# First version of a fused layer in raw Bass: layer norm, polar weights, a chunk-parallel normalised recurrence with a convergence test, and the cos/sin feed-forward branch

A Trainium2 kernel in raw Bass, reviewed for correctness before it was run.

## The reference

~~~python
import numpy as np
import jax
import jax.numpy as jnp
def _softmax(x, axis=-1):
    return jax.nn.softmax(x, axis=axis)
def _gelu(x):
    return jax.nn.gelu(x, approximate=True)
def _silu(x):
    return jax.nn.silu(x)
def _sigmoid(x):
    return jax.nn.sigmoid(x)
def _layernorm(x, axis=-1, eps=1e-05):
    m = jnp.mean(x, axis=axis, keepdims=True)
    v = jnp.var(x, axis=axis, keepdims=True)
    return (x - m) / jnp.sqrt(v + eps)
def _scatter_add(tgt, idx, src, axis=0):
    return tgt.at[idx].add(src)
def _segment_sum(src, seg, n):
    return jax.ops.segment_sum(src, seg, n)
kernel_name = 'mk_prb_d1_jaxref_r8_68d156'
def setup_inputs(seed: int=0):
    np.random.seed(seed)
    _w = jnp.asarray
    def _L0_attn_setup():
        import jax, jax.numpy as jnp
        import numpy as np
        EPS = 1e-06
        def rms(z):
            return z / jnp.sqrt(jnp.mean(z * z, axis=-1, keepdims=True) + EPS)
        def polar_orthogonal(W, iters=12):
            X = W / (jnp.linalg.norm(W) + 1e-08)
            def body(X, _):
                Xn = 1.5 * X - 0.5 * (X @ X.T @ X)
                return (Xn, None)
            X, _ = jax.lax.scan(body, X, None, length=iters)
            return X
        def _reference_tuple_inner(x, Wq, Wv, Wc, identity, W_lh, W_rh):
            B, T, C = x.shape
            O_lh = polar_orthogonal(W_lh)
            O_rh = polar_orthogonal(W_rh)
            q = jnp.einsum('btc,dc->btd', x, Wq)
            v = jnp.einsum('btc,dc->btd', x, Wv)
            def step(h, q_t):
                h_new = rms(h @ O_lh.T + q_t @ O_rh.T)
                return (h_new, h_new)
            h0 = jnp.broadcast_to(identity, (B, C))
            _, qs = jax.lax.scan(step, h0, jnp.swapaxes(q, 0, 1))
            qs = jnp.swapaxes(qs, 0, 1)
            Y = jnp.einsum('btc,dc->btd', qs * v, Wc)
            return (Y, qs)
        key = jax.random.key(seed)
        ks = jax.random.split(key, 8)
        B, T, C = (4, 512, 128)
        s = 1.0 / np.sqrt(C)
        x = jax.random.normal(ks[0], (B, T, C), dtype=jnp.float32)
        Wq = jax.random.normal(ks[1], (C, C), dtype=jnp.float32) * s
        Wv = jax.random.normal(ks[2], (C, C), dtype=jnp.float32) * s
        Wc = jax.random.normal(ks[3], (C, C), dtype=jnp.float32) * s
        identity = jax.random.uniform(ks[4], (C,), dtype=jnp.float32)
        W_lh = jax.random.normal(ks[5], (C, C), dtype=jnp.float32) * s
        W_rh = jax.random.normal(ks[6], (C, C), dtype=jnp.float32) * s
        return {'x': x, 'Wq': Wq, 'Wv': Wv, 'Wc': Wc, 'identity': identity, 'W_lh': W_lh, 'W_rh': W_rh}
    _L0_attn_in = _L0_attn_setup()
    def _L0_ffn_setup():
        import jax, jax.numpy as jnp
        import numpy as np
        INPUT_SIZE = 128
        OUTPUT_SIZE = 128
        key = jax.random.key(seed)
        kx, kt, kp, ktn, kpn = jax.random.split(key, 5)
        x = jax.random.normal(kx, (8, 256, INPUT_SIZE), dtype=jnp.float32)
        theta = jax.random.normal(kt, (INPUT_SIZE, OUTPUT_SIZE), dtype=jnp.float32) * 0.02
        phi = jax.random.normal(kp, (INPUT_SIZE, OUTPUT_SIZE), dtype=jnp.float32) * 0.02
        theta_noise = jax.random.normal(ktn, (INPUT_SIZE, OUTPUT_SIZE), dtype=jnp.float32) * 0.01
        phi_noise = jax.random.normal(kpn, (INPUT_SIZE, OUTPUT_SIZE), dtype=jnp.float32) * 0.01
        return {'x': x, 'theta': theta, 'phi': phi, 'theta_noise': theta_noise, 'phi_noise': phi_noise}
    _L0_ffn_in = _L0_ffn_setup()
    _d = {'L0_attn_x': _L0_attn_in['x'], 'L0_attn_Wq': _L0_attn_in['Wq'], 'L0_attn_Wv': _L0_attn_in['Wv'], 'L0_attn_Wc': _L0_attn_in['Wc'], 'L0_attn_identity': _L0_attn_in['identity'], 'L0_attn_W_lh': _L0_attn_in['W_lh'], 'L0_attn_W_rh': _L0_attn_in['W_rh'], 'L0_ffn_theta': _L0_ffn_in['theta'], 'L0_ffn_phi': _L0_ffn_in['phi'], 'L0_ffn_theta_noise': _L0_ffn_in['theta_noise'], 'L0_ffn_phi_noise': _L0_ffn_in['phi_noise']}
    _x0 = _d['L0_attn_x']
    _d['L0_attn_x'] = jax.random.normal(jax.random.fold_in(jax.random.key(seed), 1), (8, 512, 128), dtype=_x0.dtype)
    del _x0
    return _d
def reference(L0_attn_x, L0_attn_Wq, L0_attn_Wv, L0_attn_Wc, L0_attn_identity, L0_attn_W_lh, L0_attn_W_rh, L0_ffn_theta, L0_ffn_phi, L0_ffn_theta_noise, L0_ffn_phi_noise):
    def _L0_attn_ref(x, Wq, Wv, Wc, identity, W_lh, W_rh):
        import jax, jax.numpy as jnp
        import numpy as np
        EPS = 1e-06
        def rms(z):
            return z / jnp.sqrt(jnp.mean(z * z, axis=-1, keepdims=True) + EPS)
        def polar_orthogonal(W, iters=12):
            X = W / (jnp.linalg.norm(W) + 1e-08)
            def body(X, _):
                Xn = 1.5 * X - 0.5 * (X @ X.T @ X)
                return (Xn, None)
            X, _ = jax.lax.scan(body, X, None, length=iters)
            return X
        def _reference_tuple_inner(x, Wq, Wv, Wc, identity, W_lh, W_rh):
            B, T, C = x.shape
            O_lh = polar_orthogonal(W_lh)
            O_rh = polar_orthogonal(W_rh)
            q = jnp.einsum('btc,dc->btd', x, Wq)
            v = jnp.einsum('btc,dc->btd', x, Wv)
            def step(h, q_t):
                h_new = rms(h @ O_lh.T + q_t @ O_rh.T)
                return (h_new, h_new)
            h0 = jnp.broadcast_to(identity, (B, C))
            _, qs = jax.lax.scan(step, h0, jnp.swapaxes(q, 0, 1))
            qs = jnp.swapaxes(qs, 0, 1)
            Y = jnp.einsum('btc,dc->btd', qs * v, Wc)
            return (Y, qs)
        return _reference_tuple_inner(x, Wq, Wv, Wc, identity, W_lh, W_rh)[0]
    def _L0_ffn_ref(x, theta, phi, theta_noise, phi_noise):
        import jax, jax.numpy as jnp
        import numpy as np
        INPUT_SIZE = 128
        OUTPUT_SIZE = 128
        real = jnp.einsum('bti,io->bto', x, jnp.cos(theta + theta_noise))
        imag = jnp.einsum('bti,io->bto', x, jnp.sin(phi + phi_noise))
        return jnp.sqrt(real * real + imag * imag)
    x = L0_attn_x
    xn = _layernorm(x, axis=-1)
    x = x + _L0_attn_ref(xn, L0_attn_Wq, L0_attn_Wv, L0_attn_Wc, L0_attn_identity, L0_attn_W_lh, L0_attn_W_rh) + _L0_ffn_ref(xn, L0_ffn_theta, L0_ffn_phi, L0_ffn_theta_noise, L0_ffn_phi_noise)
    return x
_drawn_inputs = setup_inputs
def setup_inputs(seed=0):
    import zlib
    import numpy as np
    out = dict(_drawn_inputs(seed))
    spreads = {}
    factors = {'L0_attn_identity': 4.661, 'L0_ffn_theta': 8.0, 'L0_ffn_theta_noise': 8.0}
    for name, (base, spread) in spreads.items():
        noise = np.random.default_rng([zlib.crc32(name.encode()), seed]).standard_normal(out[name].shape)
        drawn = base * np.exp(spread * noise) if base else spread * noise
        out[name] = jnp.asarray(drawn.astype(out[name].dtype))
    for name, factor in factors.items():
        out[name] = (out[name] * factor).astype(out[name].dtype)
    return out
~~~

## The kernel

A first version; none has passed the check yet.

The kernel computes the whole layer in one launch. It orthogonalises the two recurrence weights with twelve Newton-Schulz steps, normalises and transposes x, and adds the magnitude of the cos and sin projections to the residual. It cuts the 512-step recurrence into 32 chunks of 16 steps per batch row, runs all chunks side by side from guessed start states, and hands chunk-end states on between passes. After four passes it compares chunk-end states, stores the result, and runs the remaining passes and a second store only if they still move. The square-root normalisation is deferred by carrying unnormalised states `WT` with their scale `RT`.

~~~python
from contextlib import ExitStack
import math
import concourse.bass as bass
from concourse import mybir
ALU = mybir.AluOpType
ACT = mybir.ActivationFunctionType
F32 = mybir.dt.float32
I32 = mybir.dt.int32
AX = mybir.AxisListType
LN_EPS = 1e-5
RMS_EPS = 1e-6
NORM_EPS = 1e-8
POLAR_ITERS = 12
STEPS = 16
WARM = 4
TOL = 4e-6
TWO_PI_A = 6.28125
TWO_PI_B = 0.0019350051879882812
TWO_PI_C = 2.0 * math.pi - TWO_PI_A - TWO_PI_B
ROUND = 12582912.0
SIN_MAX = 3.1415925
def bass_layer(nc, x, Wq, Wv, Wc, identity, W_lh, W_rh, theta, phi, theta_noise, phi_noise, out):
    B, T, C = x.shape
    P = C
    NCHUNK = T // STEPS
    GROUPS = B * NCHUNK // P
    GB = B // GROUPS
    TILES = GROUPS * STEPS
    GW = GROUPS * P
    assert P == 128 and GROUPS == 2 and GB * NCHUNK == P
    BANK = 512
    ctx = ExitStack()
    with ctx:
        def sb(name, shape, dt=F32):
            return ctx.enter_context(nc.sbuf_tensor(name, shape, dt))
        def sem(name):
            return ctx.enter_context(nc.semaphore(name))
        bank = [ctx.enter_context(nc.psum_tensor(f"bank{i}", [P, BANK], F32)) for i in range(8)]
        X = sb("X", [P, GROUPS, STEPS, C])
        XN = sb("XN", [P, GROUPS, STEPS, C])
        XNT = sb("XNT", [P, STEPS * GW])
        UT = sb("UT", [P, STEPS * GW])
        VT = sb("VT", [P, STEPS * GW])
        WT = sb("WT", [P, STEPS * GW])
        RT = sb("RT", [P, STEPS * GW])
        OUT = sb("OUT", [P, GROUPS, STEPS, C])
        EDGE = [sb(f"EDGE{g}", [P, GB, NCHUNK + 1]) for g in range(GROUPS)]
        EDGE_RI = [sb(f"EDGE_RI{g}", [P, GB, NCHUNK + 1]) for g in range(GROUPS)]
        START = [sb(f"START{g}", [P, P]) for g in range(GROUPS)]
        SQ = [sb(f"SQ{g}", [P, P]) for g in range(GROUPS)]
        MIX = [sb(f"MIX{g}", [P, P]) for g in range(GROUPS)]
        Q = [sb(f"Q{g}", [1, P]) for g in range(GROUPS)]
        MV = sb("MV", [P, TILES, 2])
        STATS = sb("STATS", [P, TILES, 6])
        RSTD = sb("RSTD", [P, TILES])
        SD = sb("SD", [P, TILES])
        WQ = sb("WQ", [P, P])
        WV = sb("WV", [P, P])
        WC = sb("WC", [P, P])
        WVT = sb("WVT", [P, P])
        WCT = sb("WCT", [P, P])
        MT = sb("MT", [P, P])
        WP = [sb(f"WP{m}", [P, P]) for m in range(2)]
        PX = [sb(f"PX{m}", [P, P]) for m in range(2)]
        PXT = [sb(f"PXT{m}", [P, P]) for m in range(2)]
        PP = [sb(f"PP{m}", [P, P]) for m in range(2)]
        SSW = sb("SSW", [P, 2])
        NRM = sb("NRM", [P, 2])
        NRE = sb("NRE", [P, 2])
        NRI = sb("NRI", [P, 2])
        H0 = sb("H0", [P, 1])
        IDENT = sb("IDENT", [P, P])
        IDENT15 = sb("IDENT15", [P, P])
        MEAN = sb("MEAN", [P, P])
        ONES = sb("ONES", [P, P])
        ONE_ROW = sb("ONE_ROW", [1, P])
        EPS_ROW = sb("EPS_ROW", [1, P])
        EPS_LN = sb("EPS_LN", [P, 1])
        ANG = sb("ANG", [P, 2, P])
        NOISE = sb("NOISE", [P, 2, P])
        TURN = sb("TURN", [P, 2, P])
        CS = sb("CS", [P, 2 * P])
        FSQ = sb("FSQ", [P, 2, BANK])
        FS = sb("FS", [P, 2, 2, P])
        FR = sb("FR", [P, 2, 2, P])
        RINV = sb("RINV", [P, TILES])
        DIFF = [sb(f"DIFF{g}", [P, P]) for g in range(GROUPS)]
        SAME = sb("SAME", [P, GROUPS])
        SAMES = sb("SAMES", [1, GROUPS])
        FLAG = sb("FLAG", [1, 2], I32)
        x_view = x.rearrange("(g b) (k j) c -> g (b k) j c", g=GROUPS, j=STEPS)
        out_view = out.rearrange("(g b) (k j) c -> g (b k) j c", g=GROUPS, j=STEPS)
        XQ = 4
        QS = STEPS // XQ
        names = """w_loaded h0_loaded ang_loaded consts_ready ident_ready
            polar_ss polar_tot polar_nrm polar_inv polar_nre polar_x0 w_transposed wt_copied
            gram_done pp_done next_done px_copied pxt_copied
            stats_done mv_done sd_done rstd_done xn_done xt_done xt_copied mt_done mt_copied
            u_done u_copied v_done v_copied ang_sum turn_a turn_b turn_c turn_d turn_e cs_done
            ffn_done ffn_sq ffn_sum ffn_root xf_done
            edge_init start_saved pv_done rt_done rinv_done y_done out_done
            same_e same_d same_q same_done same_tot flag_ready stored edge_same""".split()
        S = {n: sem(n) for n in names}
        x_loaded = [sem(f"x_loaded{q}") for q in range(XQ)]
        w_ready = [sem(f"w_ready{g}") for g in range(GROUPS)]
        y_ready = [sem(f"y_ready{g}") for g in range(GROUPS)]
        m_ready = [sem(f"m_ready{g}") for g in range(GROUPS)]
        sq_ready = [sem(f"sq_ready{g}") for g in range(GROUPS)]
        q_ready = [sem(f"q_ready{g}") for g in range(GROUPS)]
        s_ready = [sem(f"s_ready{g}") for g in range(GROUPS)]
        r_ready = [sem(f"r_ready{g}") for g in range(GROUPS)]
        ri_ready = [sem(f"ri_ready{g}") for g in range(GROUPS)]
        Y = [bank[0], bank[1]]
        SUM = [bank[2], bank[3]]
        FILL = bank[4:8]
        GRAM = [bank[0], bank[1]]
        NEXT = [bank[2], bank[3]]
        NEXTT = [bank[4], bank[5]]
        PRE = [bank[6], bank[7]]
        def cols(j, g):
            return bass.ds(j * GW + g * P, P)
        def edge_new(buf):
            return buf[:, :, 1:NCHUNK + 1]
        def edge_old(buf):
            return buf[:, :, 0:NCHUNK]
        def split(ap):
            return ap.rearrange("p (b k) -> p b k", b=GB)
        def state(j, g):
            return edge_new(EDGE[g]) if j is LAST else WT[:, cols(j, g)]
        LAST = "last"
        block = ctx.enter_context(nc.Block())
        @block.sync
        def _(sp):
            for src, dst in ((W_lh, WP[0]), (W_rh, WP[1]), (Wq, WQ), (Wv, WV), (Wc, WC)):
                sp.dma_start(dst[:, :], src).then_inc(S["w_loaded"], 16)
            for q in range(XQ):
                for g in range(GROUPS):
                    sp.dma_start(X[:, g, q * QS:(q + 1) * QS, :],
                                 x_view[g, :, q * QS:(q + 1) * QS, :]).then_inc(x_loaded[q], 16)
            def store(t):
                for j in range(QS, STEPS + 1, QS):
                    sp.wait_ge(S["out_done"], t * TILES + j * GROUPS)
                    for g in range(GROUPS):
                        sp.dma_start(out_view[g, :, j - QS:j, :],
                                     OUT[:, g, j - QS:j, :]).then_inc(S["stored"], 16)
                sp.wait_ge(S["stored"], 16 * (t + 1) * XQ * GROUPS)
            store(0)
            sp.wait_ge(S["flag_ready"], 1)
            more = sp.value_load(FLAG[0:1, 0:1], min_val=0, max_val=1)
            with sp.If(more > 0):
                store(1)
            sp.end_ifs()
        @block.gpsimd
        def _(pool):
            pool.memset(IDENT[:, :], 0.0).then_inc(S["ident_ready"], 1)
            pool.wait_ge(S["ident_ready"], 1)
            pool.affine_select(out=IDENT[:, :], in_=IDENT[:, :], compare_op=ALU.not_equal, fill=1.0, base=0,
                               pattern=[[-1, P]], channel_multiplier=1).then_inc(S["ident_ready"], 1)
            def pass_pool(p):
                for g in range(GROUPS):
                    pool.wait_ge(ri_ready[g], p + 1)
                    pool.tensor_tensor(split(START[g][:, :]), edge_new(EDGE[g]), edge_new(EDGE_RI[g]),
                                       ALU.mult).then_inc(S["start_saved"], 1)
                for j in range(STEPS - 1):
                    for g in range(GROUPS):
                        pool.wait_ge(r_ready[g], p * STEPS + j + 1)
                        pool.tensor_tensor(Q[g][:, :], RT[0:1, cols(j, g)], RT[0:1, cols(j, g)],
                                           ALU.mult).then_inc(q_ready[g], 1)
            pool.wait_ge(S["edge_init"], 5)
            with pool.Fori(0, WARM) as p:
                pass_pool(p)
            pool.wait_ge(S["flag_ready"], 1)
            more = pool.value_load(FLAG[0:1, 0:1], min_val=0, max_val=1)
            with pool.If(more > 0):
                with pool.Fori(WARM, NCHUNK) as p:
                    pass_pool(p)
            pool.end_ifs()
        @block.scalar
        def _(act):
            for src, dst in ((theta, ANG[:, 0, :]), (phi, ANG[:, 1, :]),
                             (theta_noise, NOISE[:, 0, :]), (phi_noise, NOISE[:, 1, :])):
                act.dma_start(dst, src).then_inc(S["ang_loaded"], 16)
            act.dma_start(H0[:, :], identity.rearrange("(c a) -> c a", a=1)).then_inc(S["h0_loaded"], 16)
            act.wait_ge(S["turn_e"], 1)
            act.activation(CS[:, :], ANG[:, :, :].rearrange("p a n -> p (a n)"), ACT.Sin).then_inc(S["cs_done"], 1)
            act.wait_ge(S["polar_tot"], 1)
            act.activation(NRM[:, :], PRE[0][:, 0:2], ACT.Sqrt).then_inc(S["polar_nrm"], 1)
            def polar(it):
                for m in range(2):
                    act.wait_ge(S["next_done"], it * 4 + 2 * m + 2)
                    act.copy(PX[m][:, :], NEXT[m][:, 0:P]).then_inc(S["px_copied"], 1)
            with act.Fori(0, POLAR_ITERS) as it:
                polar(it)
            for q in range(XQ):
                act.wait_ge(S["mv_done"], (q + 1) * QS * GROUPS)
                sl = slice(q * QS * GROUPS, (q + 1) * QS * GROUPS)
                act.activation(SD[:, sl], MV[:, sl, 1:2].rearrange("p t o -> p (t o)"), ACT.Sqrt,
                               bias=EPS_LN[:, :]).then_inc(S["sd_done"], 1)
            for i in range(TILES // 4):
                act.wait_ge(S["xt_done"], i + 1)
                act.copy(XNT[:, i * BANK:(i + 1) * BANK], PRE[i % 2][:, :]).then_inc(S["xt_copied"], 1)
            for i in range(TILES // 4):
                act.wait_ge(S["u_done"], i + 1)
                act.copy(UT[:, i * BANK:(i + 1) * BANK], FILL[i % 2][:, :]).then_inc(S["u_copied"], 1)
                act.wait_ge(S["v_done"], i + 1)
                act.copy(VT[:, i * BANK:(i + 1) * BANK], FILL[2 + i % 2][:, :]).then_inc(S["v_copied"], 1)
            for i in range(TILES // 2):
                act.wait_ge(S["ffn_done"], i + 1)
                if i >= 2:
                    act.wait_ge(S["ffn_sum"], i - 1)
                act.activation(FSQ[:, i % 2, :], FILL[i % 2][:, :], ACT.Square).then_inc(S["ffn_sq"], 1)
                act.wait_ge(S["ffn_sum"], i + 1)
                if i >= 2:
                    act.wait_ge(S["xf_done"], i - 1)
                act.activation(FR[:, i % 2], FS[:, i % 2], ACT.Sqrt).then_inc(S["ffn_root"], 1)
            def pass_act(p):
                for j in range(STEPS):
                    n = p * STEPS + j
                    for g in range(GROUPS):
                        w = edge_new(EDGE[g]) if j == STEPS - 1 else split(WT[:, cols(j, g)])
                        act.wait_ge(w_ready[g], n + 1)
                        act.activation(split(SQ[g][:, :]), w, ACT.Square).then_inc(sq_ready[g], 1)
                        act.wait_ge(s_ready[g], n + 1)
                        act.activation(RT[:, cols(j, g)], SUM[g][:, 0:P], ACT.Sqrt).then_inc(r_ready[g], 1)
            with act.Fori(0, WARM) as p:
                pass_act(p)
            act.wait_ge(S["flag_ready"], 1)
            more = act.value_load(FLAG[0:1, 0:1], min_val=0, max_val=1)
            with act.If(more > 0):
                with act.Fori(WARM, NCHUNK) as p:
                    pass_act(p)
            act.end_ifs()
        @block.vector
        def _(dve):
            dve.memset(ONES[:, :], 1.0).then_inc(S["consts_ready"], 1)
            dve.memset(MEAN[:, :], 1.0 / C).then_inc(S["consts_ready"], 1)
            dve.memset(ONE_ROW[:, :], 1.0).then_inc(S["consts_ready"], 1)
            dve.memset(EPS_ROW[:, :], RMS_EPS).then_inc(S["consts_ready"], 1)
            dve.memset(EPS_LN[:, :], LN_EPS).then_inc(S["consts_ready"], 1)
            for g in range(GROUPS):
                dve.memset(EDGE[g][:, :, :], 0.0).then_inc(S["edge_init"], 1)
                dve.memset(EDGE_RI[g][:, :, :], 1.0).then_inc(S["edge_init"], 1)
            dve.wait_ge(S["w_loaded"], 5 * 16)
            for m in range(2):
                dve.tensor_tensor_reduce(out=PP[m][:, :], in0=WP[m][:, :], in1=WP[m][:, :], scale=1.0, scalar=0.0,
                                         op0=ALU.mult, op1=ALU.add,
                                         accum_out=SSW[:, m:m + 1]).then_inc(S["polar_ss"], 1)
            dve.wait_ge(S["ident_ready"], 2)
            dve.tensor_scalar(IDENT15[:, :], IDENT[:, :], 1.5, None, ALU.mult).then_inc(S["consts_ready"], 1)
            dve.wait_ge(S["h0_loaded"], 16)
            dve.wait_ge(S["edge_init"], 4)
            for g in range(GROUPS):
                dve.tensor_scalar(EDGE[g][:, :, 0:1], EDGE[g][:, :, 0:1], H0[:, 0:1], None,
                                  ALU.add).then_inc(S["edge_same"], 1)
            dve.wait_ge(S["edge_same"], GROUPS)
            dve.sem_inc(S["edge_init"], 1)
            for g in range(GROUPS):
                dve.sem_inc(ri_ready[g], 1)
            dve.wait_ge(S["ang_loaded"], 4 * 16)
            dve.tensor_tensor(ANG[:, :, :], ANG[:, :, :], NOISE[:, :, :], ALU.add).then_inc(S["ang_sum"], 1)
            dve.wait_ge(S["ang_sum"], 1)
            dve.tensor_scalar(ANG[:, 0, :], ANG[:, 0, :], math.pi / 2, None, ALU.add).then_inc(S["ang_sum"], 1)
            dve.wait_ge(S["ang_sum"], 2)
            dve.tensor_scalar(TURN[:, :, :], ANG[:, :, :], 0.5 / math.pi, ROUND, ALU.mult,
                              ALU.add).then_inc(S["turn_a"], 1)
            dve.wait_ge(S["turn_a"], 1)
            dve.tensor_scalar(TURN[:, :, :], TURN[:, :, :], ROUND, None, ALU.subtract).then_inc(S["turn_b"], 1)
            dve.wait_ge(S["turn_b"], 1)
            for n, part in enumerate((TWO_PI_A, TWO_PI_B, TWO_PI_C)):
                dve.scalar_tensor_tensor(out=ANG[:, :, :], in0=TURN[:, :, :], scalar=-part, in1=ANG[:, :, :],
                                         op0=ALU.mult, op1=ALU.add).then_inc(S["turn_c"], 1)
                dve.wait_ge(S["turn_c"], n + 1)
            dve.tensor_scalar(ANG[:, :, :], ANG[:, :, :], SIN_MAX, -SIN_MAX, ALU.min,
                              ALU.max).then_inc(S["turn_e"], 1)
            dve.wait_ge(S["polar_nrm"], 1)
            dve.tensor_scalar(NRE[:, :], NRM[:, :], NORM_EPS, None, ALU.add).then_inc(S["polar_nre"], 1)
            dve.wait_ge(S["polar_nre"], 1)
            dve.reciprocal(NRI[:, :], NRE[:, :]).then_inc(S["polar_inv"], 1)
            dve.wait_ge(S["polar_inv"], 1)
            dve.wait_ge(S["w_transposed"], 1)
            for m in range(2):
                dve.tensor_scalar(PX[m][:, :], WP[m][:, :], NRI[:, m:m + 1], None,
                                  ALU.mult).then_inc(S["polar_x0"], 1)
                dve.tensor_scalar(PXT[m][:, :], PRE[1][:, m * P:(m + 1) * P], NRI[:, m:m + 1], None,
                                  ALU.mult).then_inc(S["polar_x0"], 1)
            dve.tensor_copy(WVT[:, :], PRE[1][:, 2 * P:3 * P]).then_inc(S["wt_copied"], 1)
            dve.tensor_copy(WCT[:, :], PRE[1][:, 3 * P:4 * P]).then_inc(S["wt_copied"], 1)
            with dve.Fori(0, POLAR_ITERS) as it:
                for m in range(2):
                    dve.wait_ge(S["gram_done"], it * 2 + m + 1)
                    dve.scalar_tensor_tensor(out=PP[m][:, :], in0=GRAM[m][:, 0:P], scalar=-0.5,
                                             in1=IDENT15[:, :], op0=ALU.mult, op1=ALU.add).then_inc(S["pp_done"], 1)
                for m in range(2):
                    dve.wait_ge(S["next_done"], it * 4 + 2 * m + 2)
                    dve.tensor_copy(PXT[m][:, :], NEXTT[m][:, 0:P]).then_inc(S["pxt_copied"], 1)
            for q in range(XQ):
                dve.wait_ge(x_loaded[q], 16 * GROUPS)
                tiles = [(j, g) for j in range(q * QS, (q + 1) * QS) for g in range(GROUPS)]
                for j, g in tiles:
                    t = j * GROUPS + g
                    dve.bn_stats(STATS[:, t, :], X[:, g, j, :]).then_inc(S["stats_done"], 1)
                for j, g in tiles:
                    t = j * GROUPS + g
                    dve.wait_ge(S["stats_done"], t + 1)
                    dve.bn_aggr(MV[:, t, :], STATS[:, t, :]).then_inc(S["mv_done"], 1)
                n = len(tiles)
                dve.wait_ge(S["sd_done"], q + 1)
                dve.reciprocal(RSTD[:, q * n:(q + 1) * n], SD[:, q * n:(q + 1) * n]).then_inc(S["rstd_done"], 1)
                dve.wait_ge(S["rstd_done"], q + 1)
                for j, g in tiles:
                    t = j * GROUPS + g
                    dve.tensor_scalar(XN[:, g, j, :], X[:, g, j, :], MV[:, t, 0:1], RSTD[:, t:t + 1],
                                      ALU.subtract, ALU.mult).then_inc(S["xn_done"], 1)
            dve.wait_ge(S["mt_done"], 1)
            dve.tensor_copy(MT[:, :], GRAM[0][:, 0:P]).then_inc(S["mt_copied"], 1)
            for i in range(TILES // 2):
                dve.wait_ge(S["ffn_sq"], i + 1)
                if i >= 2:
                    dve.wait_ge(S["ffn_root"], i - 1)
                sq = FSQ[:, i % 2, :].rearrange("p (t a c) -> p t a c", t=2, a=2)
                dve.tensor_tensor(FS[:, i % 2], sq[:, :, 0, :], sq[:, :, 1, :], ALU.add).then_inc(S["ffn_sum"], 1)
                dve.wait_ge(S["ffn_root"], i + 1)
                dve.tensor_tensor(XN[:, :, i, :], X[:, :, i, :], FR[:, i % 2], ALU.add).then_inc(S["xf_done"], 1)
            def pass_dve(p):
                for j in range(STEPS):
                    n = p * STEPS + j
                    for g in range(GROUPS):
                        if j == 0:
                            dve.wait_ge(y_ready[g], n + 1)
                            dve.tensor_tensor(split(MIX[g][:, :]), split(Y[g][:, 0:P]), edge_old(EDGE_RI[g]),
                                              ALU.mult).then_inc(m_ready[g], 1)
                            dve.wait_ge(m_ready[g], n + 1)
                            dve.tensor_tensor(WT[:, cols(j, g)], MIX[g][:, :], UT[:, cols(j, g)],
                                              ALU.add).then_inc(w_ready[g], 1)
                            continue
                        dve.wait_ge(r_ready[g], n)
                        dve.tensor_tensor(MIX[g][:, :], UT[:, cols(j, g)], RT[:, cols(j - 1, g)],
                                          ALU.mult).then_inc(m_ready[g], 1)
                        dve.wait_ge(y_ready[g], n + 1)
                        dve.wait_ge(m_ready[g], n + 1)
                        if j == STEPS - 1:
                            dve.wait_ge(S["start_saved"], (p + 1) * GROUPS)
                            dve.tensor_tensor(edge_new(EDGE[g]), split(MIX[g][:, :]), split(Y[g][:, 0:P]),
                                              ALU.add).then_inc(w_ready[g], 1)
                        else:
                            dve.tensor_tensor(WT[:, cols(j, g)], MIX[g][:, :], Y[g][:, 0:P],
                                              ALU.add).then_inc(w_ready[g], 1)
                for g in range(GROUPS):
                    dve.wait_ge(r_ready[g], p * STEPS + STEPS)
                    dve.reciprocal(edge_new(EDGE_RI[g]), split(RT[:, cols(STEPS - 1, g)])).then_inc(ri_ready[g], 1)
            def tail_dve(t):
                dst = PV
                for j in range(STEPS - 1):
                    dve.tensor_tensor(dst[:, j * GW:(j + 1) * GW], VT[:, j * GW:(j + 1) * GW],
                                      WT[:, j * GW:(j + 1) * GW], ALU.mult).then_inc(S["pv_done"], 1)
                for g in range(GROUPS):
                    dve.tensor_tensor(split(dst[:, cols(STEPS - 1, g)]), split(VT[:, cols(STEPS - 1, g)]),
                                      edge_new(EDGE[g]), ALU.mult).then_inc(S["pv_done"], 1)
                dve.wait_ge(S["rt_done"], t + 1)
                dve.reciprocal(RINV[:, :], SUM[0][:, 0:TILES]).then_inc(S["rinv_done"], 1)
                dve.wait_ge(S["rinv_done"], t + 1)
                if t:
                    dve.wait_ge(S["stored"], 16 * XQ * GROUPS)
                for i in range(TILES):
                    j, g = divmod(i, GROUPS)
                    dve.wait_ge(S["y_done"], t * TILES + i + 1)
                    dve.scalar_tensor_tensor(out=OUT[:, g, j, :], in0=FILL[i % 4][:, 0:P], scalar=RINV[:, i:i + 1],
                                             in1=XN[:, g, j, :], op0=ALU.mult,
                                             op1=ALU.add).then_inc(S["out_done"], 1)
            PV = XNT
            dve.wait_ge(S["u_copied"], TILES // 4)
            dve.wait_ge(S["v_copied"], TILES // 4)
            with dve.Fori(0, WARM) as p:
                pass_dve(p)
            for g in range(GROUPS):
                dve.wait_ge(ri_ready[g], WARM + 1)
                dve.tensor_tensor(split(DIFF[g][:, :]), edge_new(EDGE[g]), edge_new(EDGE_RI[g]),
                                  ALU.mult).then_inc(S["same_e"], 1)
            for g in range(GROUPS):
                dve.wait_ge(S["same_e"], g + 1)
                dve.tensor_tensor(DIFF[g][:, :], DIFF[g][:, :], START[g][:, :], ALU.subtract).then_inc(S["same_d"], 1)
            for g in range(GROUPS):
                dve.wait_ge(S["same_d"], g + 1)
                dve.tensor_tensor(DIFF[g][:, :], DIFF[g][:, :], DIFF[g][:, :], ALU.mult).then_inc(S["same_q"], 1)
            for g in range(GROUPS):
                dve.wait_ge(S["same_q"], g + 1)
                dve.tensor_scalar(DIFF[g][:, :], DIFF[g][:, :], TOL * TOL, None, ALU.is_le, ALU.add,
                                  accum_out=SAME[:, g:g + 1]).then_inc(S["same_done"], 1)
            dve.wait_ge(S["same_tot"], 1)
            dve.tensor_copy(SAMES[:, :], SUM[1][0:1, 0:GROUPS]).then_inc(S["same_e"], 1)
            dve.wait_ge(S["same_e"], GROUPS + 1)
            dve.tensor_tensor(SAMES[:, 0:1], SAMES[:, 0:1], SAMES[:, 1:2], ALU.add).then_inc(S["same_e"], 1)
            dve.wait_ge(S["same_e"], GROUPS + 2)
            dve.tensor_scalar(FLAG[:, 0:1], SAMES[:, 0:1], GROUPS * P * P - 0.5, None,
                              ALU.is_lt).then_inc(S["flag_ready"], 1)
            tail_dve(0)
            dve.wait_ge(S["flag_ready"], 1)
            more = dve.value_load(FLAG[0:1, 0:1], min_val=0, max_val=1)
            with dve.If(more > 0):
                with dve.Fori(WARM, NCHUNK) as p:
                    pass_dve(p)
                tail_dve(1)
            dve.end_ifs()
        @block.tensor
        def _(pe):
            pe.wait_ge(S["consts_ready"], 6)
            pe.wait_ge(S["ident_ready"], 2)
            pe.wait_ge(S["w_loaded"], 5 * 16)
            pe.wait_ge(S["polar_ss"], 2)
            pe.matmul(PRE[0][:, 0:2], ONES[:, :], SSW[:, :], start=True, stop=True).then_inc(S["polar_tot"], 1)
            for i, w in enumerate((WP[0], WP[1], WV, WC)):
                last = pe.transpose(PRE[1][:, i * P:(i + 1) * P], w[:, :], IDENT[:, :])
            last.then_inc(S["w_transposed"], 1)
            pe.wait_ge(S["polar_x0"], 4)
            with pe.Fori(0, POLAR_ITERS) as it:
                for m in range(2):
                    pe.wait_ge(S["px_copied"], it * 2)
                    pe.wait_ge(S["pxt_copied"], it * 2)
                    pe.matmul(GRAM[m][:, 0:P], PX[m][:, :], PX[m][:, :], start=True,
                              stop=True).then_inc(S["gram_done"], 1)
                for m in range(2):
                    pe.wait_ge(S["pp_done"], it * 2 + m + 1)
                    pe.matmul(NEXTT[m][:, 0:P], PP[m][:, :], PXT[m][:, :], start=True,
                              stop=True).then_inc(S["next_done"], 1)
                    pe.matmul(NEXT[m][:, 0:P], PXT[m][:, :], PP[m][:, :], start=True,
                              stop=True).then_inc(S["next_done"], 1)
            pe.wait_ge(S["wt_copied"], 2)
            for i in range(TILES // 4):
                pe.wait_ge(S["xn_done"], 4 * i + 4)
                if i >= 2:
                    pe.wait_ge(S["xt_copied"], i - 1)
                for k in range(4):
                    j, g = divmod(4 * i + k, GROUPS)
                    last = pe.transpose(PRE[i % 2][:, k * P:(k + 1) * P], XN[:, g, j, :], IDENT[:, :])
                last.then_inc(S["xt_done"], 1)
            pe.wait_ge(S["pxt_copied"], POLAR_ITERS * 2)
            pe.wait_ge(S["px_copied"], POLAR_ITERS * 2)
            pe.matmul(GRAM[0][:, 0:P], WQ[:, :], PXT[1][:, :], start=True, stop=True).then_inc(S["mt_done"], 1)
            pe.wait_ge(S["mt_copied"], 1)
            for i in range(TILES // 4):
                pe.wait_ge(S["xt_copied"], i + 1)
                if i >= 2:
                    pe.wait_ge(S["u_copied"], i - 1)
                pe.matmul(FILL[i % 2][:, :], MT[:, :], XNT[:, i * BANK:(i + 1) * BANK], start=True,
                          stop=True).then_inc(S["u_done"], 1)
                if i >= 2:
                    pe.wait_ge(S["v_copied"], i - 1)
                pe.matmul(FILL[2 + i % 2][:, :], WVT[:, :], XNT[:, i * BANK:(i + 1) * BANK], start=True,
                          stop=True).then_inc(S["v_done"], 1)
            pe.wait_ge(S["cs_done"], 1)
            pe.wait_ge(S["u_copied"], TILES // 4)
            for i in range(TILES // 2):
                if i >= 2:
                    pe.wait_ge(S["ffn_sq"], i - 1)
                for g in range(GROUPS):
                    last = pe.matmul(FILL[i % 2][:, g * 2 * P:(g + 1) * 2 * P], XNT[:, cols(i, g)], CS[:, :],
                                     start=True, stop=True)
                last.then_inc(S["ffn_done"], 1)
            for g in range(GROUPS):
                pe.wait_ge(S["edge_init"], 5)
                pe.matmul(split(Y[g][:, 0:P]), PXT[0][:, :], edge_old(EDGE[g]), start=True,
                          stop=True).then_inc(y_ready[g], 1)
            def pass_pe(p):
                for j in range(STEPS):
                    n = p * STEPS + j
                    for g in range(GROUPS):
                        pe.wait_ge(w_ready[g], n + 1)
                        w = edge_old(EDGE[g]) if j == STEPS - 1 else split(WT[:, cols(j, g)])
                        pe.matmul(split(Y[g][:, 0:P]), PXT[0][:, :], w, start=True,
                                  stop=True).then_inc(y_ready[g], 1)
                        if j:
                            pe.wait_ge(q_ready[g], p * (STEPS - 1) + j)
                        q = Q[g] if j else ONE_ROW
                        pe.matmul(SUM[g][:, 0:P], EPS_ROW[:, :], q[:, :], start=True, stop=False)
                        pe.wait_ge(sq_ready[g], n + 1)
                        pe.matmul(SUM[g][:, 0:P], MEAN[:, :], SQ[g][:, :], start=False,
                                  stop=True).then_inc(s_ready[g], 1)
            def tail_pe(t):
                PV = XNT
                for g in range(GROUPS):
                    pe.wait_ge(r_ready[g], (NCHUNK if t else WARM) * STEPS)
                for i in range(TILES):
                    j, g = divmod(i, GROUPS)
                    last = pe.matmul(SUM[0][:, i:i + 1], RT[0:1, cols(j, g)], ONE_ROW[0:1, 0:1],
                                     start=True, stop=True)
                last.then_inc(S["rt_done"], 1)
                for i in range(TILES):
                    j, g = divmod(i, GROUPS)
                    if j < STEPS - 1:
                        pe.wait_ge(S["pv_done"], t * (STEPS + 1) + j + 1)
                    else:
                        pe.wait_ge(S["pv_done"], t * (STEPS + 1) + j + g + 1)
                    if t * TILES + i >= 4:
                        pe.wait_ge(S["out_done"], t * TILES + i - 3)
                    pe.matmul(FILL[i % 4][:, 0:P], PV[:, cols(j, g)], WCT[:, :], start=True,
                              stop=True).then_inc(S["y_done"], 1)
            with pe.Fori(0, WARM) as p:
                pass_pe(p)
            pe.wait_ge(S["same_done"], GROUPS)
            pe.matmul(SUM[1][:, 0:GROUPS], ONES[:, :], SAME[:, :], start=True, stop=True).then_inc(S["same_tot"], 1)
            tail_pe(0)
            pe.wait_ge(S["flag_ready"], 1)
            more = pe.value_load(FLAG[0:1, 0:1], min_val=0, max_val=1)
            with pe.If(more > 0):
                with pe.Fori(WARM, NCHUNK) as p:
                    pass_pe(p)
                tail_pe(1)
            pe.end_ifs()
_INS = ['L0_attn_x', 'L0_attn_Wq', 'L0_attn_Wv', 'L0_attn_Wc', 'L0_attn_identity', 'L0_attn_W_lh', 'L0_attn_W_rh',
        'L0_ffn_theta', 'L0_ffn_phi', 'L0_ffn_theta_noise', 'L0_ffn_phi_noise']
_OUTS = [((8, 512, 128), 'float32')]
def kernel(**inputs):
    import numpy as _np
    import concourse.bacc as _bacc
    from concourse import mybir as _mybir
    from concourse.bass_utils import run_bass_kernel_spmd as _run
    nc = _bacc.Bacc("TRN2", target_bir_lowering=False, num_devices=1)
    arrays, args = {}, []
    for name in _INS:
        a = _np.ascontiguousarray(inputs[name])
        arrays[f"in_{name}_dram"] = a
        args.append(nc.dram_tensor(f"in_{name}_dram", a.shape, _mybir.dt.from_np(a.dtype), kind="ExternalInput").ap())
    for i, (shape, dtype) in enumerate(_OUTS):
        dt = _mybir.dt.from_np(_np.dtype(dtype))
        args.append(nc.dram_tensor(f"out_{i}_dram", shape, dt, kind="ExternalOutput").ap())
    bass_layer(nc, *args)
    r = _run(nc, [arrays], core_ids=[0])
    return r.results[0]["out_0_dram"]
~~~

## The check

The check is the build for the chip, then a run in the instruction-level simulator with its race detector on. The run must end, and the outputs must be finite and agree with the reference within bounds. The ways it can end:

A. it passes
B. a data race: two accesses to the same memory (SBUF, PSUM or DRAM) that nothing orders, a PSUM bank conflict among them
C. a semaphore race: a wait that different increments can meet, or an increment or clear that is not ordered with a wait and can change what the wait sees
D. deadlock or hang: instructions wait on each other for ever, whether the build finds the cycle, the simulator stops, or the run times out
E. NaN or inf turns up in an output or on the way
F. wrong values: finite, but they differ from the reference by more than the check allows
G. a read of memory that was never written or still holds another tile's data, or an access out of bounds
H. the build refuses the kernel: no space, an operand or instruction that the hardware rules do not allow, or a check of the builder such as low-precision accumulation
I. the chip stops the program with an error

## The review, before the run

**Space.** Eight 16 KiB buffers take 128 KiB per partition and the rest is small, so SBUF holds them. The eight PSUM tensors fill all eight banks. About 78 semaphores are used.

**PSUM aliases.** `GRAM`/`Y` are banks 0-1, `NEXT`/`SUM` banks 2-3, `NEXTT` banks 4-5 and `PRE` banks 6-7. `FILL = bank[4:8]`, so `FILL[2]` is `PRE[0]` and `FILL[3]` is `PRE[1]`.
- `GRAM` to `Y`: PE waits for `mt_copied`. Safe.
- `NEXT`/`NEXTT` to `SUM`/`FILL[0:2]`: PE waits for `px_copied` and `pxt_copied` at 24. Safe.
- `PRE[1]` weight transposes: `wt_copied` at 2 guards the reuse. Safe.
- `PRE` to `FILL[2:4]`: doubtful, worked out here. The transpose loop runs i = 0..7 and waits `xt_copied >= i - 1`, so PE ends it knowing only that copies 0..5 are done. ACT's copy 6 reads bank 6 and copy 7 reads bank 7. In the projection loop PE waits `pe.wait_ge(S["xt_copied"], i + 1)`, which is 1 at i = 0 and 2 at i = 1. It then writes `FILL[2 + i % 2]`, banks 6 and 7. The `v_copied` wait starts only at i = 2.
- The waits in between do not help. `mt_copied` comes from DVE, whose last direct wait on ACT is `sd_done`, before any of ACT's XNT copies. Nothing orders copies 6 and 7 before the first two V matmuls. Waiting for `xt_copied` at 8 before the loop would. Timing may usually favour the copies, but no semaphore does.

**Recurrence, per pass with n = 16p + j.**
- `y_ready` starts at 1 and is n + 2 after PE's step n; DVE's next step asks for n + 2.
- `q_ready` reaches 15p + j before PE's step j. `Q` is rewritten only after `r_ready`, which follows the matmul that read it.
- `SUM` reuse follows from DVE's `r_ready` wait and PE's `w_ready` wait. `SQ`, `WT` and `RT` reuse is ordered the same way.
- `EDGE` is rewritten after `start_saved >= 2(p + 1)` and after `y_ready`.
- `EDGE_RI`: DVE writes it with `dve.reciprocal(edge_new(EDGE_RI[g]), ...)` at the end of a pass. DVE reads it at j = 0 of the next pass behind `y_ready` alone. That matmul depends on `w_ready`, not on the reciprocal, and DVE never waits for `ri_ready` inside the pass. For g = 0 this is a same-engine read after write with no semaphore. The Trainium skill, "VectorE: DVE Perf Modes", says the drain does not make such a read safe. Elsewhere the code guards this case, as with `m_ready`.

**Other counts.** Polar: `next_done` at 4·it + 2m + 2 matches two matmuls per matrix. Feed-forward: `FSQ`, `FS`, `FR` and `FILL[0:2]` each have a two-deep guard. Tail: `pv_done` has 17 per tail, `out_done` allows four banks, and the second tail waits for `stored` at 128. Loads wait for full DMA totals. No circular wait found.

**Numerics.** `PP = 1.5I - 0.5XᵀX` gives X·PP and its transpose correctly. `MT` is (O_rh·Wq)ᵀ. With w_j = s_{j-1}z_j, the term eps·s² through `EPS_ROW` and `Q` is exact. Scales grow by roughly 1.4 per step, a few hundred over a chunk. Angles are reduced and clamped before `Sin`. If four passes do not converge, the fallback runs all 32.

**Uninitialised reads.** `EDGE`, `EDGE_RI`, `FLAG` and every `SUM` column read are written first.

**Build.** The merge of a size-1 axis in `MV[:, sl, 1:2].rearrange("p t o -> p (t o)")` and the engine control-flow calls could be refused. Nothing shown says so.

**Least trusted place.** The hand-over of banks 6 and 7 from `PRE` to `FILL[2:4]`, then the unguarded `EDGE_RI` read.

Chances: A 6%, B 77%, C 3%, D 3%, E 1%, F 2%, G 1%, H 6%, I 1%.

Forecast: B

## The result

The version failed with a data race.

~~~text
PsumBankConflict: PSUM bank conflict (core 0): PE WRITE(bank6) and the earlier Activation READ(bank6) both use PSUM bank 6, partitions 0-31, and nothing orders them: the earlier instruction is Activation instruction #42 and engine PE is only synchronized with Activation instructions through #41. Two engines may not access one 2048-byte PSUM bank within the same 32-partition quadrant at the same time, reads included and whether or not their bytes overlap (here partitions 0-127 on Activation and 0-127 on PE): the bank is one single-ported RAM per partition and the hardware does not arbitrate. On trn2 the NEFF runs to completion and NRT reports TRAINIUM_NC_ERROR_TYPE_PSUM_COLLISION (NRT_EXEC_COMPLETED_WITH_ERR, code 1004), a colliding read can return corrupted data and a colliding Activation or DVE write is mostly dropped; measured for every pairing of a PE write, an Activation read or write and a DVE read or write in one block, clean across quadrants and across banks. Order the two with a semaphore wait, or put them on different banks. (neuron-cc's scheduler fences such pairs, in a pass concourse does not run; Tile serializes the accesses to each PSUM bank.)
Prior Instruction I-386 : ACT TensorCopy wait:S[xt_done]>=7 out=[dt.float32@XNT_set+3072:[[4096, 128], [1, 512]]] in=[dt.float32@bank6_set:[[512, 128], [1, 512]]]  update:S[xt_copied]++1
Current Instruction I-1883 :  PE Matmult out=[dt.float32@bank6_set:[[512, 128], [1, 512]]] in=[dt.float32@XNT_set:[[4096, 128], [1, 512]], dt.float32@WVT_set:[[128, 128], [1, 128]]] start_tensor_calc=True stop_tensor_calc=True tile_size=(128, 128) tile_position=(0, 0)  update:S[v_done]++1
~~~

## The repair

A later version passed the same check. Against the failing version:

~~~diff
--- before.py
+++ after.py
@@ -326,6 +326,7 @@
                     n = p * STEPS + j
                     for g in range(GROUPS):
                         if j == 0:
+                            dve.wait_ge(ri_ready[g], p + 1)
                             dve.wait_ge(y_ready[g], n + 1)
                             dve.tensor_tensor(split(MIX[g][:, :]), split(Y[g][:, 0:P]), edge_old(EDGE_RI[g]),
                                               ALU.mult).then_inc(m_ready[g], 1)
@@ -437,6 +438,7 @@
             pe.wait_ge(S["px_copied"], POLAR_ITERS * 2)
             pe.matmul(GRAM[0][:, 0:P], WQ[:, :], PXT[1][:, :], start=True, stop=True).then_inc(S["mt_done"], 1)
             pe.wait_ge(S["mt_copied"], 1)
+            pe.wait_ge(S["xt_copied"], TILES // 4)
             for i in range(TILES // 4):
                 pe.wait_ge(S["xt_copied"], i + 1)
                 if i >= 2:
~~~

## Which parts matter

Each of these was run through the same check:

- only the part of the repair at lines 329 to 329 (from `dve.wait_ge(y_ready[g], n + 1)`) of the failing version: failed with a data race, as before
- only the part of the repair at lines 440 to 440 (from `for i in range(TILES // 4):`) of the failing version: failed with a data race ("RaceCondition: Single-core race (core 0) / READ(EDGE_RI0) without proper synchronization with prior op WRITE(EDGE_RI0) which is DVE instruction #278, but this READ is only synchronized with DVE instructions through #277. / Prior Instruction I-1374 : DVE Reciprocal wait:S[r_ready0]>=R[DVE_tmp_1357] out=[dt.float32@EDGE_RI0_set+1:[[132, 128], [33, 4], [1, 32]]] in=[dt.float32@RT_set+3840:[[4096, 128], [1, 128]]]  update:S[ri_ready0]++1")

## Why

**The fault.** Two names share banks 6 and 7. `PRE = [bank[6], bank[7]]` holds the transposes of `XN`, and `FILL = bank[4:8]` makes `FILL[2]` bank 6 and `FILL[3]` bank 7. PE moves from the first use to the second without waiting for ACT's last two reads.

**Order of events.**
- `TILES` is 32, so the transpose loop has trips i = 0..7. From i = 2 it waits `pe.wait_ge(S["xt_copied"], i - 1)`. On trip 7 that is 6, which covers ACT copies 0..5.
- PE then waits for `pxt_copied` (polar work, raised by DVE), for `px_copied` (polar work, earlier in ACT's order) and for `mt_copied`. DVE raises `mt_copied` after `mt_done`, which carries only what PE had waited for; DVE's last direct wait on ACT before that is `sd_done`, ahead of every XNT copy. None of these covers copy 6 or 7.
- On trip 0 of the projection loop the `xt_copied` wait is for 1. It guards the XNT block that the matmul reads, not the bank that it writes. The `v_copied` wait starts at i = 2. PE therefore writes `FILL[2]` with no wait that covers copy 6.

**The message.** The prior instruction is an ACT copy with `wait:S[xt_done]>=7` into `XNT_set+3072`. Since 3072 = 6 × 512, it is copy 6, reading bank 6. The current instruction is a PE matmul with `WVT` that reads XNT at offset 0 and writes bank 6, so it is trip 0 of the projection loop. "Only synchronized with Activation instructions through #41" against #42 matches copy 5 known and copy 6 not. Trip 1 has the same gap for copy 7 and bank 7: it waits for `xt_copied` at 2. The message stops at the first conflict.

**The second fault.** It lay behind the first. Each pass ends with `dve.reciprocal(edge_new(EDGE_RI[g]), ...)`. The next pass begins by reading `edge_old(EDGE_RI[g])`, for group 0 behind `y_ready` alone (group 1's read also follows a wait for `m_ready[0]`, raised by a DVE op after both reciprocals). Columns 1..31 belong to both views. The matmul behind `y_ready` needs `EDGE`, through `w_ready`, and not the reciprocal.

The second message fits this. In code order the instruction before group 0's reciprocal (#278) is group 1's last add. DVE knows that add is done, because group 1's reciprocal waits on `r_ready[1]`, which follows from it. It has waited on nothing that follows from #278.

**The repair.** Both added lines are needed, and the runs of parts show it.
- `pe.wait_ge(S["xt_copied"], TILES // 4)` waits for all eight copies, so banks 6 and 7 have been read before either is written. With only this line, the bank conflict goes and the `EDGE_RI0` race is reported.
- `dve.wait_ge(ri_ready[g], p + 1)` waits for the previous pass's reciprocal. `ri_ready` starts at 1 through `sem_inc` and gains 1 per pass, so p + 1 means p reciprocals done. With only this line, the run still fails with a data race, as before.

Both cure by order: each waits on the completion of the very instruction that had been left out. The new DVE wait cannot hang, since all increments it needs stand earlier in DVE's own code. After the PE line, the per-trip `xt_copied` wait in the projection loop is redundant; dropping it is not run.

**Not settled.** The message says that nothing orders the two accesses, not that they overlapped in simulated time. Whether either race changed a value is not shown.

## On a chip

The bank conflict would do harm on a chip if copy 6 or 7 is still reading, or has not begun, when PE writes: the Trainium skill's "PSUM — Partial Sum Buffer" and the tool message both give error 1004 and corrupted reads for overlapping accesses, and by the code a copy that starts late would move V data into `XNT`. For the `EDGE_RI` race harm is not shown: the skill's "VectorE: DVE Perf Modes" measured stale same-engine reads, but also that one intervening DVE op removed them, and group 1's reciprocal stands between group 0's reciprocal and its reader.

## The review in hindsight

The review was right, in letter and in place. The deciding step was listing every bank with two names and counting the last wait of the old use: "PE ends it knowing only that copies 0..5 are done". It then followed `mt_copied` back through DVE to `sd_done`, which closed a path that might have ordered the copies. The fix it named, waiting for `xt_copied` at 8 before the loop, is one of the two lines of the repair.

It also named the second fault, the `EDGE_RI` read "behind `y_ready` alone", which the run with only the PE line confirmed.

One omission lies there. It supported the claim with the skill's statement that the drain does not make such a read safe, and left out that the same page found one intervening DVE op to remove the stale read. Group 1's reciprocal is such an op for group 0. The missing order was real for the checker, but harm on a chip is not shown.

## What to carry to other kernels

When a PSUM bank passes from one phase to the next under another name, count how many reads of the old phase the writer has waited for at its first write to each bank: a two-deep guard leaves the last two reads open when its loop ends. A wait that guards an operand's data need not guard the bank being written. In a loop over passes, check the reads at the top against the writes at the bottom of the previous trip, on the same engine too, and look for a wait that follows from that very write. Run the check again after each repair, since one reported race can hide another.
